# A change to a kernel

A Trainium2 kernel in raw Bass. Each change is traced through the code before it is run; then its result is given, and at the end why.

## The inputs

From the reference program:

~~~python
kernel_name = 'mk_macaron_d4_jaxref_r8_d0d5e8'
~~~

The reference program's inputs, by name, type and shape:

~~~text
L0_attn_src: float32 [16, 256, 128]
L0_attn_Wq: float32 [128, 128]
L0_attn_bq: float32 [128]
L0_attn_Wk: float32 [128, 128]
L0_attn_bk: float32 [128]
L0_attn_Wv: float32 [128, 128]
L0_attn_bv: float32 [128]
L0_attn_Wo: float32 [128, 128]
L0_attn_bo: float32 [128]
L0_ffn_wg: float32 [64, 128]
L0_ffn_shared_w1: float32 [768, 128]
L0_ffn_shared_w2: float32 [128, 384]
L0_ffn_expert_w1: float32 [64, 768, 128]
L0_ffn_expert_w2: float32 [64, 128, 384]
L1_attn_in_W: float32 [128, 128]
L1_attn_in_b: float32 [128]
L1_attn_log_dt: float32 [128]
L1_attn_C: float32 [128, 32, 2]
L1_attn_log_A_real: float32 [128, 32]
L1_attn_A_imag: float32 [128, 32]
L1_attn_D_skip: float32 [128]
L1_attn_glu_W: float32 [256, 128]
L1_attn_glu_b: float32 [256]
L1_attn_out_W: float32 [128, 128]
L1_attn_out_b: float32 [128]
L1_ffn_U1: float32 [128, 32]
L1_ffn_V1: float32 [32, 512]
L1_ffn_b1: float32 [512]
L1_ffn_U2: float32 [512, 32]
L1_ffn_V2: float32 [32, 128]
L1_ffn_b2: float32 [128]
L2_attn_Wq: float32 [128, 128]
L2_attn_Wk: float32 [128, 128]
L2_attn_Wv: float32 [128, 128]
L2_attn_Wo: float32 [128, 128]
L2_attn_global_token_indices: int32 [16]
L2_ffn_W1: float32 [512, 128]
L2_ffn_b1: float32 [512]
L2_ffn_W2: float32 [128, 512]
L2_ffn_b2: float32 [128]
L3_attn_ln_w: float32 [128]
L3_attn_ln_b: float32 [128]
L3_attn_in_proj_w: float32 [512, 128]
L3_attn_conv_w: float32 [256, 1, 4]
L3_attn_conv_b: float32 [256]
L3_attn_x_proj_w: float32 [40, 256]
L3_attn_dt_proj_w: float32 [256, 8]
L3_attn_dt_proj_b: float32 [256]
L3_attn_A_log: float32 [256, 16]
L3_attn_D: float32 [256]
L3_attn_out_proj_w: float32 [128, 256]
L3_ffn_qw: float32 [128, 128]
L3_ffn_qb: float32 [128]
L3_ffn_kw: float32 [128, 32]
L3_ffn_kb: float32 [32]
L3_ffn_vw: float32 [128, 32]
L3_ffn_vb: float32 [32]
L3_ffn_ow: float32 [128, 128]
L3_ffn_ob: float32 [128]
L3_ffn_gate_w: float32 [128, 8]
L3_ffn_w1: float32 [8, 128, 256]
L3_ffn_w2: float32 [8, 256, 128]
L3_ffn_norm1_w: float32 [128]
L3_ffn_norm2_w: float32 [128]
~~~

## The kernel

This version passes the check below. Parts that the changes do not touch are left out, as marked.

~~~python
from contextlib import ExitStack
import concourse.bass as bass
from concourse import mybir
F32 = mybir.dt.float32
BF16 = mybir.dt.bfloat16
U32 = mybir.dt.uint32
I32 = mybir.dt.int32
ALU = mybir.AluOpType
ACT = mybir.ActivationFunctionType
AX_X = mybir.AxisListType.X
P = 128
D = 128
TOKENS = 4096
SEQ = 256
TILES = TOKENS // P
TPG = 4
GROUPS = TILES // TPG
GT = TPG * P
# ... lines 19 to 27 left out
class Phase:
# ... lines 29 to 37 left out
    def sb(self, name, shape, dt=F32):
        return self.ctx.enter_context(self.nc.sbuf_tensor(f"{self.name}_{name}", shape, dt))
    def bank(self, name, dt=F32):
        return self.ctx.enter_context(self.nc.psum_tensor(f"{self.name}_{name}", [P, 512], dt))
    def pair(self, name):
        return self.ctx.enter_context(self.nc.psum_tensor(f"{self.name}_{name}", [P, 1024], F32))
    def sem(self, name):
        self.sems.append(self.nc.alloc_semaphore(f"{self.name}_{name}"))
        return self.sems[-1]
# ... lines 47 to 91 left out
class Rsqrt:
    def __init__(self, ph, c, name, n, y=None):
# ... lines 94 to 107 left out
    def pool(self, g, k):
        nc, v, y, t = self.nc, self.v[:, :], self.y[:, :], self.t[:, :]
        g.wait_ge(self.seeded, k + 1)
        for i in range(3):
            n = 11 * k + 4 * i
            if i:
                g.wait_ge(self.newton, n)
            nc.gpsimd.tensor_tensor(t, y, y, ALU.mult).then_inc(self.newton, 1)
            g.wait_ge(self.newton, n + 1)
            nc.gpsimd.tensor_tensor(t, t, v, ALU.mult).then_inc(self.newton, 1)
            hold(g, self.mark, self.newton, n + 2)
            nc.gpsimd.tensor_scalar(t, t, -0.5, 1.5, ALU.mult, ALU.add).then_inc(self.newton, 1)
            g.wait_ge(self.newton, n + 3)
            nc.gpsimd.tensor_tensor(y, y, t, ALU.mult).then_inc(self.newton if i < 2 else self.solved, 1)
    def dve_newton(self, v, k=0):
        nc, w, y, t = self.nc, self.v[:, :], self.y[:, :], self.t[:, :]
        v.wait_ge(self.seeded, k + 1)
        for i in range(3):
            n = 8 * k + 3 * i
            if i:
                v.wait_ge(self.newton, n)
            nc.vector.tensor_tensor(t, y, y, ALU.mult).then_inc(self.newton, 1)
            v.wait_ge(self.newton, n + 1)
            nc.vector.scalar_tensor_tensor(out=t, in0=t, scalar=-0.5, in1=w, op0=ALU.mult, op1=ALU.mult).then_inc(self.newton, 1)
            v.wait_ge(self.newton, n + 2)
            nc.vector.scalar_tensor_tensor(out=y, in0=t, scalar=1.5, in1=y, op0=ALU.add, op1=ALU.mult
                                           ).then_inc(self.newton if i < 2 else self.solved, 1)
# ... lines 135 to 167 left out
    def pool(self, g):
        self.rsqrt.pool(g, 0)
# ... lines 170 to 198 left out
    def pool(self, g, part):
        if self.rsqrt[part] is not None:
            self.rsqrt[part].pool(g, 0)
    def wait(self, eng, last):
        part = self.part(last)
# ... lines 204 to 217 left out
    def __init__(self, ph, c, x, perm=None, norm=True, late=False):
# ... lines 219 to 223 left out
        self.bank = ph.bank("front")
# ... lines 225 to 270 left out
        made, out = ph.sem("made"), ph.sem("converted")
# ... lines 272 to 335 left out
class Ternary:
    MAGIC = 1.5 * 2.0 ** 23
    MADE = 12
    def __init__(self, nc, ctx):
        self.nc, self.made = nc, False
# ... lines 341 to 343 left out
        self.tmp, self.part, self.scale = ph.sb("t_tmp", [P, 512]), ph.sb("t_part", [P, 2]), ph.sb("t_scale", [P, 2])
        self.weights, self.steps, self.sums = (ph.sem(x) for x in ("t_weights", "t_steps", "t_sums"))
        self.made = True
    def sp(self, sp, w):
        for dst, src in ((self.w1, "L2_ffn_W1"), (self.w2, "L2_ffn_W2")):
# ... lines 349 to 353 left out
        V, tmp, part, steps = self.nc.vector, self.tmp, self.part, self.steps
# ... lines 355 to 388 left out
def lowrank_ffn(nc, c, name, w):
    with Phase(nc, name) as ph:
# ... lines 391 to 400 left out
        (weights, others, half, biased, p_done, pT_ready, h_done, gelu_done, q_done, qT_ready, o_done, o_free) = (
            ph.sem(s) for s in ("weights", "others", "half", "biased", "p_done", "pT_ready", "h_done", "gelu_done", "q_done",
                                "qT_ready", "o_done", "o_free"))
# ... lines 404 to 436 left out
        def _(v):
            def rest(k):
# ... lines 439 to 457 left out
        def _(a):
            def gelu(k):
# ... lines 460 to 464 left out
                for f in range(4):
                    nc.scalar.activation(hT[k % 2][:, f, :], hb[f][:, :], ACT.Gelu_apprx_tanh,
                                         bias=b1[:, f:f + 1]).then_inc(gelu_done, 1)
# ... lines 468 to 532 left out
def ternary_ffn(nc, c, name, w):
    with Phase(nc, name) as ph:
# ... lines 535 to 543 left out
        weights, half, biased, h_done, gelu_done, o_done, o_free = (
            ph.sem(s) for s in ("weights", "half", "biased", "h_done", "gelu_done", "o_done", "o_free"))
# ... lines 546 to 583 left out
        def _(a):
            def gelu(k, p, fs):
                for f in fs:
                    a.wait_ge(h_done, 4 * k + f + 1)
                    nc.scalar.activation(hT[p][:, f, :], hb[f][:, :], ACT.Gelu,
                                         bias=b1[:, f:f + 1]).then_inc(gelu_done, 1)
# ... lines 590 to 639 left out
class RoutingApart:
    E, K, CAP = 8, 2, 1280
    DEPTH, LATE = 4, 4
# ... lines 643 to 645 left out
        self.nc, self.c, self.m, self.source, self.bank = ph.nc, c, m, source, bank
# ... lines 647 to 657 left out
        self.before = [ph.sb(f"before{i}", [P, TPG, E], BF16) for i in range(2)]
# ... lines 659 to 672 left out
        return sum(self.group(a, 5) is not None or self.ranked(a) is not None for a in range(b))
# ... lines 674 to 705 left out
    def pool(self, g, b, step_done):
        if self.group(b, 4) is not None:
            self.pool_row(g, self.group(b, 4))
        tiles = self.tiles(b)
        for k, (n, t) in enumerate(tiles):
            if t == 0:
                self.pool_begin(g, n)
            if b < self.paced_until:
                g.wait_ge(step_done, 16 * b + (7 + 5 * k if len(tiles) == 2 else 4 + 3 * k))
            self.pool_tile(g, n, t)
            if t == TPG - 1:
                self.pool_end(g, n)
# ... lines 718 to 738 left out
        V, k, E, K = self.nc.vector, self.passes(b), self.E, self.K
# ... lines 740 to 753 left out
        V = self.nc.vector
# ... lines 755 to 764 left out
        V, u, E, K = self.nc.vector, n % 2, self.E, self.K
# ... lines 766 to 782 left out
        V, u, E = self.nc.vector, n % self.DEPTH, self.E
# ... lines 784 to 853 left out
class FullAttention:
    NB, SUBS, LEAD, NX = 16, 8, 14, 7
    DK = 8
    def __init__(self, ph, c, wq, wk, wv, wo, bq=None, bk=None, bv=None, bo=None, addend=None, kept=None):
        def ring(name, n, shape, dt=F32):
            return [ph.sb(f"{name}{i}", shape, dt) for i in range(n)]
        self.nc, self.c, self.ph = ph.nc, c, ph
# ... lines 861 to 883 left out
            ph.sem(s) for s in ("made", "shift_ready", "rows", "xb_ready", "turned", "xnT_ready", "qk_done",
                                "qkT_ready", "qk_in", "v_done", "v_ready"))
# ... lines 886 to 956 left out
    def pool(self, g, more=None):
        for b in self.blocks():
            if self.xb is not None and self.real(b + 4):
                self.pool_residual(g, b + 4)
            if b == -4:
                self.norms.pool(g, 1)
            if more:
                more(b)
            if self.kept is not None and self.real(b):
                for f in range(16 * b, 16 * b + 16):
                    self.pool_cut(g, f)
# ... lines 968 to 1024 left out
    def dve_values(self, v, n):
# ... lines 1026 to 1031 left out
        src = self.pb[:, 0:2 * P].rearrange("p (a q i d) -> p a q i d", q=2, i=4, d=8)
# ... lines 1033 to 1087 left out
    def act_normal(self, a, n):
# ... lines 1089 to 1091 left out
        for t in range(2 * n, 2 * n + 2):
            self.nc.scalar.activation(self.xn[n % 2][:, t % 2, :], self.c.x[:, t, :], ACT.Identity,
                                      bias=self.shift[:, t:t + 1], scale=self.norms.y[:, t:t + 1]
# ... lines 1095 to 1296 left out
    def pe(self, pe, weights, others=None):
# ... lines 1298 to 1332 left out
W_KZ = 383
class StateKernel:
    N, M = 32, 32
    PI = 3.141592653589793
# ... lines 1337 to 1339 left out
    MAGIC = 1.5 * 2.0 ** 23
    def __init__(self, ph, w, kz):
        self.nc, self.w, self.kz = ph.nc, w, kz
        N, M = self.N, self.M
# ... lines 1344 to 1355 left out
        self.loaded, self.placed, self.step, self.to_act, self.from_act, self.stored = (
            ph.sem(f"kz_{s}") for s in ("loaded", "placed", "step", "to_act", "from_act", "stored"))
    def sp_load(self, sp):
        for dst, src in ((self.ldt, "log_dt"), (self.cc, "C"), (self.lar, "log_A_real"), (self.ai, "A_imag"),
                         (self.dsk, "D_skip")):
# ... lines 1361 to 1365 left out
    def pool(self, g):
        self.nc.gpsimd.iota(self.mi[:, 0:16], pattern=[[1, 16]], base=0, channel_multiplier=0).then_inc(self.placed, 1)
        self.nc.gpsimd.iota(self.mi[:, 16:32], pattern=[[16, 16]], base=0, channel_multiplier=0
                            ).then_inc(self.placed, 1)
# ... lines 1370 to 1381 left out
    def steps(self, v):
        V, N, M, PI, MAGIC = self.nc.vector, self.N, self.M, self.PI, self.MAGIC
# ... lines 1384 to 1411 left out
        for part in (self.C1, self.C2, self.C3):
# ... lines 1413 to 1417 left out
        link(V.scalar_tensor_tensor(out=turns[:, :, :], in0=argi[:, :, :], scalar=-1.0, in1=argi[:, :, :],
                                    op0=ALU.mult, op1=ALU.min))
# ... lines 1420 to 1482 left out
class Routing:
    E, K, CAP, F = 64, 8, 160, 3
    DEPTH = 8
# ... lines 1486 to 1488 left out
    def __init__(self, ph, c, m, front, logits, hidden, out, kept=GROUPS):
# ... lines 1490 to 1504 left out
        self.before = [ph.sb(f"before{i}", [P, TPG, E], BF16) for i in range(2)]
# ... lines 1506 to 1522 left out
        for dst, src in ((self.w1, "L0_ffn_shared_w1"), (self.w2, "L0_ffn_shared_w2")):
# ... lines 1524 to 1594 left out
        V, u = self.nc.vector, n % 2
# ... lines 1596 to 1613 left out
        V, u, E = self.nc.vector, n % self.DEPTH, self.E
# ... lines 1615 to 1620 left out
        V, u, E = self.nc.vector, n % self.DEPTH, self.E
        v.wait_ge(self.ranked, n + 1)
        r3 = self.rank.rearrange("p (t e) -> p t e", t=TPG)
        V.scalar_tensor_tensor(out=self.valid[:, :, :], in0=r3, scalar=float(self.CAP), in1=self.mask[:, :, :],
                               op0=ALU.is_lt, op1=ALU.mult)
# ... lines 1626 to 1719 left out
class BlockAttention:
# ... lines 1721 to 1743 left out
            ph.sem(s) for s in ("made", "rows", "xb_ready", "turned", "xnT_ready", "qk_done",
                                "qkT_ready", "v_done", "v_ready"))
# ... lines 1746 to 1780 left out
    def pool(self, g, others):
        self.norms.pool(g, 0)
        self.pool_setup(g)
        self.norms.pool(g, 1)
        g.wait_ge(*others)
        for b in self.steps():
            for n in (range(2) if b == -5 else (b + 6,)):
                if self.real(n):
                    self.pool_residual(g, n)
            if self.group(b, 6) is not None:
                self.r.pool_send(g, self.group(b, 6))
# ... lines 1792 to 1890 left out
        A, c = self.nc.scalar, self.c
# ... lines 1892 to 1901 left out
    def act_queries_keys(self, a, n):
# ... lines 1903 to 1905 left out
        for x, (bias, s) in enumerate(((self.bq, self.DK ** -0.5), (self.bk, 1.0))):
            self.nc.scalar.activation(self.qkT[n % 2][:, x, :], self.fb[:, 2 * P * x:2 * P * x + 2 * P], ACT.Identity,
                                      bias=bias[:, 0:1], scale=s).then_inc(self.qkT_ready, 1)
# ... lines 1909 to 2105 left out
        weights, others, ready = ph.sem("weights"), ph.sem("others"), ph.sem("ready")
# ... lines 2107 to 2140 left out
class WindowMask:
    HALF, NG = 32, 16
    STEPS = 5 + NG + 2 * 7
    def __init__(self, nc, ctx):
        self.nc, self.made = nc, False
        self.addend = ctx.enter_context(nc.sbuf_tensor("addend", [P, 2, SEQ], F32))
        self.kept = ctx.enter_context(nc.sbuf_tensor("kept", [P, 2, SEQ], I32))
    def within(self, ph):
        NG = self.NG
# ... lines 2150 to 2155 left out
        self.made = True
    def sp(self, sp, w):
        sp.dma_start(self.gi[:, :], w["L2_attn_global_token_indices"][0, :].partition_broadcast(P)).then_inc(self.tokens, 16)
    def pool(self):
        self.nc.gpsimd.iota(self.posi[:, :], pattern=[[P, 2]], base=0, channel_multiplier=1).then_inc(self.placed, 1)
        self.nc.gpsimd.iota(self.cposi, pattern=[[1, SEQ]], base=0, channel_multiplier=0).then_inc(self.placed, 1)
# ... lines 2162 to 2197 left out
        weights = ph.sem("weights")
# ... lines 2199 to 2236 left out
class Mixture:
    def __init__(self, nc, ctx, name, E):
# ... lines 2239 to 2247 left out
        self.rows_cleared, self.tables_cleared = (
            ctx.enter_context(nc.semaphore(f"{name}_{n}_cleared")) for n in ("rows", "tables"))
# ... lines 2250 to 2358 left out
        self.loaded = [ph.sem(f"loaded{i}") for i in range(places)]
# ... lines 2360 to 2368 left out
def experts(nc, c, name, w, m, mats, E, C1, KC, A, gated, sub=SUB, U=4, unroll=None):
    rows, tables, apart = m.rows, m.tables, m.apart
    with Phase(nc, name) as ph:
        R = m.R
        S = A * sub
# ... lines 2374 to 2387 left out
        loaded = [ph.sem(f"loaded{i}") for i in range(U)]
# ... lines 2389 to 2392 left out
        V = unroll or U
# ... lines 2394 to 2398 left out
        def _(sp):
            def load(i, u):
# ... lines 2401 to 2405 left out
                sp.dma_start(row[p][:, :, :], rows[bass.ds(S * n, S), :].rearrange("(a p) r -> p a r", p=sub)
                             ).then_inc(loaded[p], 16)
# ... lines 2408 to 2413 left out
        def _(pe):
# ... lines 2415 to 2419 left out
            def turn(i, u, n):
                pe.wait_ge(loaded[u % U], 16 * use(i, u))
# ... lines 2422 to 2426 left out
            def hidden(i, u, n):
                p = u % 2
                pe.wait_ge(xe_ready, n + 1)
                if not stay:
                    pe.wait_ge(mats.loaded[u % U], mats.LOADED * use(i, u))
# ... lines 2432 to 2457 left out
        def _(a_):
            def copy(i, u, n):
                a_.wait_ge(turned, n + 1)
                nc.scalar.activation(xeT[u % 2][:, :], xb[:, 0:S], ACT.Copy).then_inc(xe_ready, 1)
            def bend(i, u, n):
                p = u % 2
                a_.wait_ge(h_done, n + 1)
                if gated:
                    nc.scalar.activation(sT[p][:, :], hb[p][1][:, 0:KC * S], ACT.Silu).then_inc(s_ready, 1)
# ... lines 2467 to 2478 left out
        def _(v):
            def step(at):
# ... lines 2481 to 2490 left out
                v.wait_ge(loaded[u % U], 16 * use(i, u))
# ... lines 2492 to 2522 left out
def combine(nc, c, name, tables):
    with Phase(nc, name) as ph:
        DEPTH = 4
        acc = [ph.sb(f"acc{i}", [P, TABLES, GT]) for i in range(DEPTH)]
        s01 = [ph.sb(f"s01{i}", [P, GT]) for i in range(2)]
        loaded = [ph.sem(f"loaded{i}") for i in range(DEPTH)]
# ... lines 2529 to 2532 left out
        def _(sp):
            def load(i, u):
# ... lines 2535 to 2537 left out
                for t in range(TABLES):
                    sp.dma_start(acc[u][:, t, :].rearrange("p (t d) -> p t d", t=TPG),
                                 tables[t][bass.ds(GT * k, GT), :].rearrange("(t p) d -> p t d", p=P)
                                 ).then_inc(loaded[u], 16)
# ... lines 2542 to 2550 left out
        def _(v):
            def sums(i, u, k):
                if not isinstance(k, int) or k >= 2:
                    v.wait_ge(applied, k - 1)
                v.wait_ge(loaded[u], 16 * TABLES * (i + 1))
# ... lines 2556 to 2576 left out
def combine_normed(nc, c, name, m, source, norm, w, out=None):
    with Phase(nc, name) as ph:
        HALF = GROUPS // 2
        both = [ph.sb(f"both{k}", [P, TPG, 2, D]) for k in range(GROUPS)]
# ... lines 2581 to 2584 left out
        loaded = [ph.sem(f"loaded{k}") for k in range(GROUPS)]
        weights, added, summed, squared, scaled, weighed = (
            ph.sem(s) for s in ("weights", "added", "summed", "squared", "scaled", "weighed"))
# ... lines 2588 to 2590 left out
        def _(sp):
            for k in range(GROUPS):
                sp.dma_start(both[k][:, :, :, :], m.all_tables[2 * GT * k:2 * GT * (k + 1), :].rearrange(
                    "(t p j) d -> p t j d", p=P, j=2)).then_inc(loaded[k], 16)
# ... lines 2595 to 2603 left out
        def _(a):
# ... lines 2605 to 2613 left out
            for k in range(GROUPS):
# ... lines 2615 to 2621 left out
                ins.then_inc(scaled, 1)
# ... lines 2623 to 2627 left out
        def _(v):
# ... lines 2629 to 2631 left out
            def apply(k):
                v.wait_ge(scaled, k + 1)
                xt, st = tiles4(c.x, k), tiles4(source, k)
                nc.vector.tensor_tensor(st, st, nw[:, :].unsqueeze(1).to_broadcast([P, TPG, D]), ALU.mult).then_inc(weighed, 1)
# ... lines 2636 to 2638 left out
            for k in range(GROUPS):
                v.wait_ge(loaded[k], 16)
# ... lines 2641 to 2668 left out
def gqa_moe(nc, c, name, w, out=None):
    m = c.mixtures[name]
    with ExitStack() as ctx:
        src = ctx.enter_context(nc.sbuf_tensor(name + "_src", [P, TILES, D], F32))
# ... lines 2673 to 2677 left out
def grouped_attention(nc, c, name, w, src, m, mats):
    with Phase(nc, name) as ph:
# ... lines 2680 to 2688 left out
        weights, others, ready, squared = (ph.sem(n) for n in ("weights", "others", "ready", "squared"))
# ... lines 2690 to 2694 left out
        def _(sp):
            for dst, s in ((bq, "qb"), (bk, "kb"), (wq, "qw"), (wk, "kw")):
                sp.dma_start(dst[:], w["L3_ffn_" + s]).then_inc(weights, 16)
            for dst, s in ((wv, "vw"), (wo, "ow")):
                sp.dma_start(dst[:], w["L3_ffn_" + s]).then_inc(others, 16)
# ... lines 2700 to 2720 left out
        def _(v):
# ... lines 2722 to 2736 left out
            def scale(n):
                r, k = of(n)
                v.wait_ge(r.solved, k + 1)
                for t in range(2):
                    nc.vector.scalar_tensor_tensor(out=src[:, 2 * n + t:2 * n + t + 1, :],
                                                   in0=sg[n % 2][:, t:t + 1, :], scalar=r.y[:, t:t + 1],
                                                   in1=nw[:, :].unsqueeze(1), op0=ALU.mult, op1=ALU.mult
                                                   ).then_inc(at.r.scaled, 1)
# ... lines 2745 to 2771 left out
class Convolution:
    CH, RING = 8, 12
    CHUNKS = D // CH
    def __init__(self, ph, kz):
# ... lines 2776 to 2779 left out
        self.loaded = [ph.sem(f"loaded{i}") for i in range(self.CHUNKS)]
    def load(self, sp, s):
        src = self.kz[self.CH * s:self.CH * s + self.CH, 0:1]
        src = bass.AP(tensor=src.tensor, offset=src.offset, ap=[[1, P], [W_KZ, self.CH], [1, SEQ]])
        sp.dma_start(self.top[s % self.RING][:, :, :], src).then_inc(self.loaded[s], 16)
# ... lines 2785 to 2812 left out
def s4d_input(nc, c, name, w, cv):
    with Phase(nc, name) as ph:
        win, bin_, bo = ph.sb("win", [P, D]), ph.sb("bin", [P, D]), ph.sb("bo", [P, D])
        fr = Front(ph, c, c.x, perm=c.mirror)
        ub = [ph.bank(f"u{i}") for i in range(2)]
        weights, u_done, u_ready, x_ready, blank = (
            ph.sem(s) for s in ("weights", "u_done", "u_ready", "x_ready", "blank"))
        block = ph.block()
        @block.sync
        def _(sp):
            sp.dma_start(win[:, :], w["L1_attn_in_W"]).then_inc(weights, 16)
            for dst, src in ((bin_, "in_b"), (bo, "out_b")):
                sp.dma_start(dst[:, :], w["L1_attn_" + src][0, :].partition_broadcast(P)).then_inc(weights, 16)
# ... lines 2826 to 2828 left out
        def _(g):
# ... lines 2830 to 2832 left out
            for k in range(GROUPS):
                g.wait_ge(fr.rows_ready, TPG * (k + 1))
                xt = tiles4(c.x, k)
                nc.gpsimd.tensor_tensor(xt, xt, bo[:, :].unsqueeze(1).to_broadcast([P, TPG, D]), ALU.add
                                        ).then_inc(blank, 1)
        @block.vector
        def _(v):
            def residual(k):
                v.wait_ge(blank, k + 2)
                xt = tiles4(c.x, k)
                nc.vector.tensor_tensor(xt, xt, fr.xn[k % 2][:, :, :], ALU.add).then_inc(x_ready, 1)
            def inputs(k):
                v.wait_ge(u_done, k + 1)
                nc.vector.tensor_tensor(
                    cv.u[:, :, 16:48].rearrange("p d (q m) -> p m q d", q=2)[:, 2 * k:2 * k + 2, :, :],
                    ub[k % 2][:, :].rearrange("p (m q d) -> p m q d", m=2, q=2),
                    bin_[:, :].unsqueeze(1).unsqueeze(1).to_broadcast([P, 2, 2, D]), ALU.add).then_inc(u_ready, 1)
            fr.dve_start(v)
            for k in range(-2, GROUPS):
# ... lines 2852 to 2855 left out
                if 0 <= k + 1 < GROUPS:
                    residual(k + 1)
                if k == 0:
                    v.wait_ge(weights, 48)
                if k >= 0:
                    inputs(k)
# ... lines 2862 to 2866 left out
        def _(pe):
            def products(k):
# ... lines 2869 to 2873 left out
                for t in range(TPG):
                    m = nc.tensor.matmul(ub[k % 2][:, t * D:(t + 1) * D], fr.xnT[k % 2][:, t * P:(t + 1) * P], win[:, :],
# ... lines 2876 to 2882 left out
def s4d_mix(nc, c, name, w, cv):
    with Phase(nc, name) as ph:
        wg, wo, bg = ph.sb("wg", [P, 2 * D]), ph.sb("wo", [P, D]), ph.sb("bg", [P, 2])
        yb = [ph.bank(f"y{i}") for i in range(2)]
        DEPTH = 4
        ys = [ph.sb(f"ys{i}", [P, 4, P]) for i in range(DEPTH)]
        sg, vT = ([ph.sb(f"{n}{i}", [P, GT]) for i in range(2)] for n in ("sg", "vT"))
        zb, ob = [[ph.bank(f"z{i}{j}") for j in range(2)] for i in range(2)], [ph.bank(f"o{i}") for i in range(2)]
        moved = [ph.sem(f"moved{i}") for i in range(DEPTH)]
        weights, y_done, y_ready, z_done, sg_ready, v_ready, o_done, o_free = (
            ph.sem(s) for s in ("weights", "y_done", "y_ready", "z_done", "sg_ready", "v_ready", "o_done", "o_free"))
# ... lines 2894 to 2905 left out
        def _(sp):
            for dst, src in ((wg, "glu_W"), (wo, "out_W"), (bg, "glu_b")):
                sp.dma_start(dst[:], w["L1_attn_" + src]).then_inc(weights, 16)
# ... lines 2909 to 2944 left out
        def _(a):
            for n in range(BANKS):
# ... lines 2947 to 2949 left out
                nc.scalar.activation(ys[n % DEPTH][:, :, :].rearrange("p g t -> p (g t)"), yb[n % 2][:, :], ACT.Gelu
# ... lines 2951 to 2957 left out
            for k in range(GROUPS):
                a.wait_ge(z_done, k + 1)
                nc.scalar.activation(sg[k % 2][:, :], zb[k % 2][1][:, :], ACT.Sigmoid, bias=bg[:, 1:2]
                                     ).then_inc(sg_ready, 1)
        @block.tensor
        def _(pe):
            def convolve(n):
                if n >= 2:
                    pe.wait_ge(y_ready, n - 1)
                for g in range(4):
                    if g % 2 == 0:
                        pe.wait_ge(cv.loaded[2 * n + g // 2], 16)
                    for part in range(2):
                        for j in range(4):
                            ch = 16 * n + 4 * g + j
                            top = cv.top[ch // cv.CH % cv.RING][:, ch % cv.CH, :]
                            m = nc.tensor.matmul(yb[n % 2][32 * j:32 * j + 32, g * P:(g + 1) * P],
# ... lines 2975 to 3003 left out
def mamba(nc, c, name, w):
    c.carried.take()
    with Phase(nc, name + "m") as ph:
        CC, N, RK = 2, 16, 8
        STEPS = GROUPS * N
        SPG = GT // SEQ
        QUARTER = N // 4
        EDGE = 1e30
        edges = (slice(SEQ, SEQ + 1), slice(0, GT, SEQ))
        def rows_of(n, shape=None, dt=F32):
            return [ph.sb(f"{n}{i}", shape or [P, GT], dt) for i in range(2)]
        win, xpw, dtw, wo = ph.sb("win", [P, 512]), ph.sb("xpw", [P, CC, P]), ph.sb("dtw", [RK, 256]), ph.sb(
# ... lines 3016 to 3022 stand in the diff
        rs = [Rsqrt(ph, c, f"ln{i}", 2 * (b - a)) for i, (a, b) in enumerate(spans)]
        gain, shift, shift2 = (ph.sb(n, [P, TILES]) for n in ("gain", "shift", "shift2"))
        xn, xnT = rows_of("xn", [P, TPG, D]), rows_of("xnT")
        xpad = rows_of("xpad", [P, SPG, SEQ + 3])
        ra, ve, yT = rows_of("ra"), rows_of("ve"), rows_of("yT")
        zs, xs, dl = ([rows_of(f"{n}{j}") for j in range(CC)] for n in ("zs", "xs", "dl"))
        DB, HH = 4, 3
        du = rows_of("du", [P, CC, GT])
        db, hh, hc = ([ph.sb(f"{n}{i}", [P, CC * GT]) for i in range(r)] for n, r in (("db", DB), ("hh", HH), ("hc", 2)))
        bs = [ph.sb(f"bs{q}", [P, QUARTER, GT]) for q in range(4)]
        dbc, rest, parts = ph.sb("dbc", [P, GT]), ph.sb("rest", [P, GT]), rows_of("parts", None, BF16)
        b_rows = [nc.dram_tensor(f"{name}_b{i}", (N, GT), F32, kind="Internal").ap() for i in range(2)]
        mb, cbk = ph.bank("misc"), ph.bank("c")
        dA = [ph.pair(f"dA{i}") for i in range(2)]
        yb = [ph.bank(f"y{i}") for i in range(CC)]
# ... lines 3038 to 3045 stand in the diff
            ph.sem(s) for s in ("xz_done", "xz_read", "conv_done", "conv_read", "silu_z", "xs_ready", "dbc_done",
                                "dbc_ready", "dt_done", "dt_read"))
        exped, soft, split, rest_ready, parts_ready, stored, dl_ready, du_ready, edge = (
            ph.sem(s) for s in ("exped", "soft", "split", "rest_ready", "parts_ready", "stored", "dl_ready", "du_ready",
                                "edge"))
        loaded = [ph.sem(f"loaded{q}") for q in range(4)]
        db_ready, dA_ready, h_ready, c_done, hc_ready, summed, yy, y_ready, o_done, o_free = (
            ph.sem(s) for s in ("db_ready", "dA_ready", "h_ready", "c_done", "hc_ready", "summed", "yy", "y_ready", "o_done",
                                "o_free"))
        nx = Following(ph, c, FOLLOWING[:2], 2 * TPG)
# ... lines 3056 to 3062 stand in the diff
            for k in range(GROUPS):
                sp.wait_ge(dbc_ready, k + 1)
                if k >= 2:
                    for q in range(4):
                        sp.wait_ge(loaded[q], 16 * (k - 1))
                sp.dma_start(b_rows[k % 2], dbc[32:32 + N, :]).then_inc(stored, 16)
# ... lines 3069 to 3075 stand in the diff
        def _(g):
            G = nc.gpsimd
            def split_rows(k, q):
                if q == 0:
                    hold(g, c.mark_g, dbc_ready, k + 1)
                    G.tensor_copy(parts[k % 2][:, :], dbc[:, :]).then_inc(split, 1)
                    g.wait_ge(split, 2 * k + 1)
                    G.tensor_tensor(rest[:, :], dbc[:, :], parts[k % 2][:, :], ALU.subtract).then_inc(rest_ready, 1)
                else:
                    g.wait_ge(split, 2 * k + 2)
                    G.tensor_tensor(rest[:, :], rest[:, :], parts[k % 2][:, :], ALU.subtract).then_inc(rest_ready, 1)
            def step_sizes(k):
                for j in range(CC):
                    g.wait_ge(soft, CC * k + j + 1)
                    G.tensor_tensor(dl[j][k % 2][:, :], ra[j][:, :], ve[j][:, :], ALU.add).then_inc(dl_ready, 1)
            def steps_by_inputs(k):
                for j in range(CC):
                    g.wait_ge(dl_ready, CC * k + j + 1)
                    G.tensor_tensor(du[k % 2][:, j, :], dl[j][k % 2][:, :], xs[j][k % 2][:, :], ALU.mult
                                    ).then_inc(du_ready, 1)
                for j in range(CC):
                    hold(g, c.mark_g, du_ready, CC * k + j + 1)
# ... lines 3098 to 3106 stand in the diff
                G.tensor_tensor(db[n % DB][:, :].rearrange("p (j t) -> p j t", j=CC), du[k % 2][:, :, :],
                                bs[s // QUARTER][:, s % QUARTER, :].unsqueeze(1).to_broadcast([P, CC, GT]), ALU.mult
                                ).then_inc(db_ready, 1)
            def gate_output(k):
                for j in range(CC):
                    g.wait_ge(yy, CC * k + j + 1)
# ... lines 3113 to 3128 stand in the diff
                    inputs(n + 1)
                if s == 2 and k >= 1:
                    gate_output(k - 1)
                if k + 1 < GROUPS:
                    if s in (9, 11):
# ... lines 3134 to 3141 left out
        def _(a):
            A = nc.scalar
            def rows(k, tiles=range(TPG)):
                part = min(k, 1)
                lo, hi = spans[part]
                a.wait_ge(scaled, 3 * (part + 1))
                if k >= 2:
                    a.wait_ge(turned, k - 1)
                for t in [TPG * k + i for i in tiles]:
                    at = hi - lo + t - lo
                    A.activation(xn[k % 2][:, t % TPG, :], c.x[:, t, :], ACT.Identity, bias=shift2[:, t:t + 1],
                                 scale=rs[part].y[:, at:at + 1]).then_inc(rows_ready, 1)
            def turned_rows(k):
                a.wait_ge(turned, k + 1)
                A.activation(xnT[k % 2][:, :], mb[:, :], ACT.Identity, bias=lnb[:, 0:1], scale=lnw[:, 0:1]
                             ).then_inc(xnT_ready, 1)
            def residual(k, tiles=range(TPG)):
                a.wait_ge(rows_ready, TPG * (k + 1))
                for t in [TPG * k + i for i in tiles]:
                    m = A.activation(c.x[:, t, :], c.x[:, t, :], ACT.Identity, bias=shift[:, t:t + 1],
                                     scale=gain[:, t:t + 1])
                if TPG - 1 in tiles:
                    m.then_inc(x_ready, 1)
            def read_xz(k, j):
                a.wait_ge(xz_done, 4 * k + j + 1)
                bank = mb[:, :] if k else first_xz[j]
                if j < CC:
                    dst, src = xpad[j][:, :, 3:], bank.rearrange("p (s l) -> p s l", s=SPG)
                else:
                    dst, src = zs[j - CC][k % 2][:, :], mb[:, :]
                    if k >= 2:
                        a.wait_ge(y_ready, CC * (k - 1))
                A.activation(dst, src, ACT.Copy).then_inc(xz_read, 1)
            def first_silus():
# ... lines 3176 to 3190 stand in the diff
                a.wait_ge(conv_read, k)
                A.activation(xs[0][k % 2][:, :], xs[0][k % 2][:, :], ACT.Silu).then_inc(xs_ready, 1)
                a.wait_ge(conv_done, CC * k + 2)
                A.activation(xs[1][k % 2][:, :], mb[:, :], ACT.Silu, bias=cb[:, 1:2]).then_inc(xs_ready, 1)
                A.preload_act_table_set("natural_log_exp_and_others")
            def read_dbc(k):
# ... lines 3197 to 3199 left out
                A.activation(dbc[:, :], mb[:, :], ACT.Copy).then_inc(dbc_ready, 1)
            def next_part(k, q):
                a.wait_ge(rest_ready, 2 * k + q)
                A.activation(parts[k % 2][32 * q + 32:P, :], rest[32 * q + 32:P, :], ACT.Copy
                             ).then_inc(split if q == 1 else parts_ready, 1)
# ... lines 3205 to 3211 stand in the diff
                    a.wait_ge(dt_read, CC * k + j + 1)
                    A.activation(ve[j][:, :], ve[j][:, :], ACT.Exp, scale=-1.0).then_inc(exped, 1)
                for j in range(CC):
                    a.wait_ge(exped, CC * k + j + 1)
# ... lines 3216 to 3257 stand in the diff
                    if s == 6:
                        read_conv(k + 1)
                    if s == 8:
                        silus(k + 1)
                    if s == 9:
# ... lines 3263 to 3265 left out
                    if s == 11:
                        next_part(k + 1, 1)
                    if s == 12:
                        softplus(k + 1)
                    if s == 13:
                        next_part(k + 1, 2)
                    if s in (4, 5, 7, 15):
                        residual(k + 1, [(4, 5, 7, 15).index(s)])
# ... lines 3274 to 3279 left out
        def _(v):
            V = nc.vector
            def statistics(part):
# ... lines 3283 to 3286 left out
                for t in range(lo, hi):
                    V.bn_aggr(mv[:, t, :], st[:, t, :]).then_inc(moments, 1)
                v.wait_ge(moments, hi)
                V.tensor_scalar(var[part][:, 0, :], mv[:, lo:hi, 1], LN_EPS, None, ALU.add).then_inc(variances, 1)
                V.tensor_scalar(var[part][:, 1, :], mv[:, lo:hi, 1], 1.0 + LN_EPS, LN_EPS * LN_EPS, ALU.mult, ALU.add
# ... lines 3292 to 3297 stand in the diff
                v.wait_ge(rs[part].solved, 1)
                y = rs[part].y
                V.scalar_tensor_tensor(out=shift2[:, lo:hi], in0=mv[:, lo:hi, 0], scalar=-1.0, in1=y[:, n:2 * n],
                                       op0=ALU.mult, op1=ALU.mult).then_inc(scaled, 1)
                V.scalar_tensor_tensor(out=shift[:, lo:hi], in0=mv[:, lo:hi, 0], scalar=-1.0, in1=y[:, 0:n],
                                       op0=ALU.mult, op1=ALU.mult).then_inc(scaled, 1)
# ... lines 3304 to 3310 stand in the diff
                                     ).then_inc(h_ready, 1)
            def outputs(n):
                v.wait_ge(h_ready, n + 1)
                v.wait_ge(c_done, n + 1)
                if n >= 2:
                    v.wait_ge(summed, CC * (n - 1))
                V.tensor_tensor(hc[n % 2][:, :].rearrange("p (j t) -> p j t", j=CC),
                                hh[n % HH][:, :].rearrange("p (j t) -> p j t", j=CC),
                                cbk[:, :].unsqueeze(1).to_broadcast([P, CC, GT]), ALU.mult).then_inc(hc_ready, 1)
            def gather(k):
                v.wait_ge(summed, N * CC * (k + 1))
                if k:
                    v.wait_ge(o_free, k)
                for j in range(CC):
                    V.scalar_tensor_tensor(out=yT[j][:, :], in0=xs[j][k % 2][:, :], scalar=dd[:, j:j + 1], in1=yb[j][:, :],
# ... lines 3326 to 3330 left out
                V.tensor_tensor(xt, xt, mb[:, :].rearrange("p (t d) -> p t d", t=TPG), ALU.add).then_inc(o_free, 1)
            statistics(0)
            scales(0)
            statistics(1)
            scales(1)
# ... lines 3336 to 3350 stand in the diff
                if n + 1 < STEPS:
                    scan(n + 1)
                if s == 0 and k >= 1:
                    gather(k - 1)
# ... lines 3355 to 3363 left out
        @block.tensor
        def _(pe):
            T = nc.tensor
            def turn(k):
# ... lines 3368 to 3373 stand in the diff
                    m = T.transpose(mb[:, t * P:(t + 1) * P], xn[k % 2][:, t, :], c.ident[:, :])
                m.then_inc(turned, 1)
            def xz(k, j):
                if j == 0:
                    pe.wait_ge(xnT_ready, k + 1)
                elif k:
                    pe.wait_ge(xz_read, 4 * k + j - CC)
                bank = mb[:, :] if k else first_xz[j]
                T.matmul(bank, win[:, j * P:(j + 1) * P], xnT[k % 2][:, :], start=True, stop=True
                         ).then_inc(xz_done, 1)
            def convolve(k, j, places):
# ... lines 3385 to 3390 left out
                for q in places:
                    m = T.matmul(out, taps[:, j, q, :], xpad[j][:, :, q:q + SEQ], start=(q == 0), stop=(q == 3))
# ... lines 3393 to 3399 left out
            def dt(k, j):
                pe.wait_ge(dbc_ready, k + 1)
                if j and k:
                    pe.wait_ge(dt_read, CC * k + 1)
                bank = mb[:, :] if k else first_dt[j]
                T.matmul(bank, dtw[:, j * P:(j + 1) * P], dbc[0:RK, :], start=True, stop=True).then_inc(dt_done, 1)
            def spread_c(n):
                k, s = divmod(n, N)
                if s == 0:
                    pe.wait_ge(parts_ready, k + 1)
                if n:
                    pe.wait_ge(hc_ready, n)
                T.matmul(cbk[:, :], sel[:, s, :], parts[k % 2][:, :], start=True, stop=True).then_inc(c_done, 1)
            def accumulate(n, j):
                k, s = divmod(n, N)
# ... lines 3415 to 3417 left out
                T.matmul(yb[j][:, :], c.ident[:, :], hc[n % 2][:, halves[j]], start=(s == 0), stop=(s == N - 1)
                         ).then_inc(summed, 1)
            def output(k):
                pe.wait_ge(y_ready, CC * (k + 1))
                pe.wait_ge(dt_read, CC * min(k + 3, GROUPS))
                if k:
                    pe.wait_ge(o_free, k)
                for t in range(TPG):
                    for j in range(CC):
# ... lines 3427 to 3448 stand in the diff
                    spread_c(n + 1)
                for j in range(CC):
                    accumulate(n, j)
                if k + 1 < GROUPS:
                    if s in (0, 1, 2, 3):
                        xz(k + 1, s)
# ... lines 3455 to 3487 left out
def program(nc, w, out, which=range(11)):
    Phase.left = []
    with ExitStack() as ctx:
        c = Consts()
        def sb(name, shape, dt=F32):
            return ctx.enter_context(nc.sbuf_tensor(name, shape, dt))
        c.x = sb("x_state", [P, TILES, D])
        c.ident, c.mirror, c.ones = (sb(n, [P, P]) for n in ("ident", "mirror", "ones"))
        c.mark_v, c.mark_g, c.mark_a, c.mark_p = (
            ctx.enter_context(nc.semaphore(f"mark_{n}")) for n in ("vector", "gpsimd", "scalar", "tensor"))
# ... lines 3498 to 3526 left out
def layouts(a):
# ... lines 3528 to 3548 left out
    plan = {
# ... lines 3550 to 3563 left out
        "L3_attn_conv_w": lambda m: m.reshape(2, P, 4).transpose(1, 0, 2), "L3_attn_conv_b": cols,
# ... lines 3565 to 3575 left out
def kernel(**inputs):
# ... lines 3577 to 3581 left out
    for name, a in layouts(inputs).items():
# ... lines 3583 to 3588 left out
~~~

## The check

Each version is built for the chip and then run in the instruction-level simulator with its race detector on. The run must end, and the outputs must be finite and agree with the reference within bounds. A version can fail by a data race, a semaphore race, a deadlock, NaN or inf, wrong values, a read of memory that it has not written, or a refusal by the build. The simulator fills memory that was never written with NaN and refuses most reads of bytes that still belong to an earlier tile.

## Change 1, to the kernel above

~~~diff
--- before.py
+++ after.py
@@ -3016,7 +3016,7 @@
             "wo", [P, CC, D])
         lnw, lnb, cw, cb = ph.sb("lnw", [P, 1]), ph.sb("lnb", [P, 1]), ph.sb("cw", [P, CC, 4]), ph.sb("cb", [P, CC])
         dtb, al, dd = ph.sb("dtb", [P, CC]), ph.sb("al", [P, CC, N]), ph.sb("dd", [P, CC])
-        self_, sel, taps = ph.sb("self", [P, N, P]), ph.sb("sel", [P, N, P], BF16), ph.sb("taps", [P, CC, 4, P])
+        sel, taps = ph.sb("sel", [P, N, P], BF16), ph.sb("taps", [P, CC, 4, P])
         st, mv = ph.sb("st", [P, TILES, 6]), ph.sb("mv", [P, TILES, 2])
         spans = ((0, TPG), (TPG, TILES))
         var = [ph.sb(f"var{i}", [P, 2, b - a]) for i, (a, b) in enumerate(spans)]
@@ -3038,8 +3038,10 @@
         halves = [slice(j * GT, (j + 1) * GT) for j in range(CC)]
         first_xz, first_conv, first_dt = (mb[:, :], dA[1][:, halves[1]], yb[0][:, :], yb[1][:, :]), (
             mb[:, :], dA[1][:, halves[0]]), (mb[:, :], cbk[:, :])
-        weights, made, padded, selected, turned_taps, rates, negated = (
-            ph.sem(s) for s in ("weights", "made", "padded", "selected", "turned_taps", "rates", "negated"))
+        weights, taps_in, made, padded, turned_taps, rates, negated, relued, first_db, z_read = (
+            ph.sem(s) for s in ("weights", "taps_in", "made", "padded", "turned_taps", "rates", "negated", "relued", "first_db",
+                                "z_read"))
+        WEIGHTS = 160
         stats, moments, variances, scaled, rows_ready, turned, xnT_ready, x_ready = (
             ph.sem(s) for s in ("stats", "moments", "variances", "scaled", "rows_ready", "turned", "xnT_ready", "x_ready"))
         xz_done, xz_read, conv_done, conv_read, silu_z, xs_ready, dbc_done, dbc_ready, dt_done, dt_read = (
@@ -3056,7 +3058,8 @@
         block = ph.block()
         @block.sync
         def _(sp):
-            for dst, src in ((lnw, "ln_w"), (lnb, "ln_b"), (win, "in_proj_w"), (cw, "conv_w"), (cb, "conv_b"),
+            sp.dma_start(cw[:], w["L3_attn_conv_w"]).then_inc(taps_in, 16)
+            for dst, src in ((lnw, "ln_w"), (lnb, "ln_b"), (win, "in_proj_w"), (cb, "conv_b"),
                              (xpw, "x_proj_w"), (dtw, "dt_proj_w"), (dtb, "dt_proj_b"), (al, "A_log"), (dd, "D"),
                              (wo, "out_proj_w")):
                 sp.dma_start(dst[:], w["L3_attn_" + src]).then_inc(weights, 16)
@@ -3069,7 +3072,7 @@
                 sp.wait_ge(stored, 16 * (k + 1))
                 for q in range(4):
                     if k >= 1:
-                        sp.wait_ge(db_ready, N * (k - 1) + QUARTER * (q + 1))
+                        sp.wait_ge(db_ready, N * (k - 1) + QUARTER * (q + 1) - 1)
                     sp.dma_start(bs[q][:, :, :], b_rows[k % 2][QUARTER * q:QUARTER * (q + 1), :].partition_broadcast(P)
                                  ).then_inc(loaded[q], 16)
         @block.gpsimd
@@ -3098,9 +3101,9 @@
                     G.memset(dl[j][k % 2][:, edges[j]], EDGE).then_inc(edge, 1)
             def inputs(n):
                 k, s = divmod(n, N)
-                if n == 0:
+                if n == 1:
                     g.wait_ge(du_ready, CC)
-                if s % QUARTER == 0:
+                if s % QUARTER == 0 or n == 1:
                     g.wait_ge(loaded[s // QUARTER], 16 * (k + 1))
                 if n >= DB:
                     g.wait_ge(h_ready, n - DB + 1)
@@ -3113,16 +3116,15 @@
                     G.tensor_tensor(yT[j][:, :], yT[j][:, :], zs[j][k % 2][:, :], ALU.mult).then_inc(y_ready, 1)
             for i in range(CC):
                 G.memset(xpad[i][:, :, 0:3], 0.0).then_inc(padded, 1)
-            G.memset(self_[:, :, :], 0.0).then_inc(made, 1)
-            rs[0].pool(g, 0)
+            g.wait_ge(scaled, 3)
+            G.memset(sel[:, :, :], 0.0).then_inc(made, 1)
             for q in range(1, 4):
                 g.wait_ge(made, q)
-                G.affine_select(out=self_[:, :, :], in_=self_[:, :, :], compare_op=ALU.not_equal, fill=1.0,
+                G.affine_select(out=sel[:, :, :], in_=sel[:, :, :], compare_op=ALU.not_equal, fill=1.0,
                                 base=-32 * q - N, pattern=[[-1, N], [0, P]], channel_multiplier=1).then_inc(made, 1)
             rs[1].pool(g, 0)
             split_rows(0, 0)
             split_rows(0, 1)
-            inputs(0)
             for n in range(STEPS):
                 k, s = divmod(n, N)
                 if n + 1 < STEPS:
@@ -3176,15 +3178,19 @@
                 for j in range(CC):
                     a.wait_ge(conv_done, j + 1)
                     A.activation(xs[j][0][:, :], first_conv[j], ACT.Silu, bias=cb[:, j:j + 1]).then_inc(xs_ready, 1)
-                for j in range(CC):
-                    a.wait_ge(xz_done, CC + j + 1)
-                    A.activation(zs[j][0][:, :], yb[j][:, :], ACT.Silu).then_inc(silu_z, 1)
+            def first_z(j):
+                a.wait_ge(xz_done, CC + j + 1)
+                A.activation(zs[j][0][:, :], yb[j][:, :], ACT.Copy).then_inc(z_read, 1)
             def read_conv(k):
                 a.wait_ge(conv_done, CC * k + 1)
                 if k >= 2:
                     a.wait_ge(yy, CC * (k - 1))
                 A.activation(xs[0][k % 2][:, :], mb[:, :], ACT.Identity, bias=cb[:, 0:1]).then_inc(conv_read, 1)
             def silus(k):
+                if k == 1:
+                    a.wait_ge(z_read, CC)
+                    for j in range(CC):
+                        A.activation(zs[j][0][:, :], zs[j][0][:, :], ACT.Silu).then_inc(silu_z, 1)
                 a.wait_ge(xz_read, 4 * k + 4 - CC)
                 for j in range(CC):
                     A.activation(zs[j][k % 2][:, :], zs[j][k % 2][:, :], ACT.Silu).then_inc(silu_z, 1)
@@ -3205,7 +3211,8 @@
             def read_dt(k, j):
                 a.wait_ge(dt_done, CC * k + j + 1)
                 bank = mb[:, :] if k else first_dt[j]
-                A.activation(ra[j][:, :], bank, ACT.Relu, bias=dtb[:, j:j + 1])
+                if k:
+                    A.activation(ra[j][:, :], bank, ACT.Relu, bias=dtb[:, j:j + 1])
                 A.activation(ve[j][:, :], bank, ACT.Abs, bias=dtb[:, j:j + 1]).then_inc(dt_read, 1)
             def softplus(k):
                 for j in range(CC):
@@ -3216,42 +3223,47 @@
                     A.activation(ve[j][:, :], ve[j][:, :], ACT.Ln, bias=1.0).then_inc(soft, 1)
             def decays(n):
                 k, s = divmod(n, N)
-                if s == 0:
+                if s == 0 and k:
                     a.wait_ge(edge, CC * (k + 1))
                 if n >= 2:
                     a.wait_ge(h_ready, n - 1)
                 for j in range(CC):
+                    if n == 0:
+                        a.wait_ge(edge, j + 1)
                     A.activation(dA[n % 2][:, halves[j]], dl[j][k % 2][:, :], ACT.Exp, scale=al[:, j, s:s + 1]
                                  ).then_inc(dA_ready, 1)
-            a.wait_ge(weights, 176)
+            A.preload_act_table(ACT.Silu)
+            a.wait_ge(taps_in, 16)
             for j in range(CC):
                 for q in range(4):
                     m = A.activation(taps[:, j, q, :], c.ident[:, :], ACT.Copy, scale=cw[:, j, q:q + 1])
             m.then_inc(turned_taps, 1)
             rows(0)
+            a.wait_ge(weights, WEIGHTS)
             turned_rows(0)
             a.wait_ge(padded, CC)
             for j in range(CC):
                 read_xz(0, j)
-            a.wait_ge(made, 4)
-            A.activation(sel[:, :, :], self_[:, :, :], ACT.Copy).then_inc(selected, 1)
             first_silus()
+            A.preload_act_table_set("natural_log_exp_and_others")
+            A.activation(al[:, :, :], al[:, :, :], ACT.Exp).then_inc(rates, 1)
             read_dbc(0)
+            first_z(0)
             read_dt(0, 0)
             read_dt(0, 1)
-            A.activation(al[:, :, :], al[:, :, :], ACT.Exp).then_inc(rates, 1)
             softplus(0)
-            next_part(0, 1)
-            next_part(0, 2)
             a.wait_ge(negated, 1)
             decays(0)
+            decays(1)
+            first_z(1)
             rows(1)
             turned_rows(1)
-            residual(0)
             for n in range(STEPS):
                 k, s = divmod(n, N)
-                if n + 1 < STEPS:
+                if 1 <= n < STEPS - 1:
                     decays(n + 1)
+                if n == 14:
+                    residual(0)
                 if k + 1 < GROUPS:
                     if s in (1, 2, 3, 4):
                         read_xz(k + 1, s - 1)
@@ -3292,6 +3304,8 @@
                                 ).then_inc(variances, 1)
                 v.wait_ge(variances, 2 * (part + 1))
                 rs[part].dve(v, var[part][:, :, :].rearrange("p i t -> p (i t)"), 0, 1.0, 0.0)
+                if part == 0:
+                    rs[0].dve_newton(v)
             def scales(part):
                 lo, hi = spans[part]
                 n = hi - lo
@@ -3304,7 +3318,10 @@
                 V.tensor_scalar(gain[:, lo:hi], y[:, 0:n], 1.0, None, ALU.add).then_inc(scaled, 1)
             def scan(n):
                 v.wait_ge(dA_ready, CC * (n + 1))
-                v.wait_ge(db_ready, n + 1)
+                if n == 0:
+                    v.wait_ge(first_db, 1)
+                else:
+                    v.wait_ge(db_ready, n)
                 if n >= HH:
                     v.wait_ge(hc_ready, n - HH + 1)
                 V.tensor_tensor_scan(hh[n % HH][:, :], dA[n % 2][:, :], db[n % DB][:, :], 0.0, ALU.mult, ALU.add
@@ -3336,15 +3353,23 @@
             v.wait_ge(rates, 1)
             V.tensor_scalar(al[:, :, :], al[:, :, :], -1.0, None, ALU.mult).then_inc(negated, 1)
             for j in range(CC):
+                v.wait_ge(dt_done, j + 1)
+                V.tensor_scalar(ra[j][:, :], first_dt[j], dtb[:, j:j + 1], 0.0, ALU.add, ALU.max).then_inc(relued, 1)
+            for q in (1, 2):
+                v.wait_ge(rest_ready, q)
+                V.tensor_copy(parts[0][32 * q + 32:P, :], rest[32 * q + 32:P, :]).then_inc(split if q == 1 else parts_ready, 1)
+            for j in range(CC):
                 v.wait_ge(soft, j + 1)
+                v.wait_ge(relued, j + 1)
                 V.tensor_tensor(dl[j][0][:, :], ra[j][:, :], ve[j][:, :], ALU.add).then_inc(dl_ready, 1)
-            for j in range(CC):
                 v.wait_ge(dl_ready, j + 1)
                 v.wait_ge(xs_ready, j + 1)
                 V.tensor_tensor(du[0][:, j, :], dl[j][0][:, :], xs[j][0][:, :], ALU.mult).then_inc(du_ready, 1)
-            for j in range(CC):
                 v.wait_ge(du_ready, j + 1)
                 V.memset(dl[j][0][:, edges[j]], EDGE).then_inc(edge, 1)
+            v.wait_ge(loaded[0], 16)
+            V.tensor_tensor(db[0][:, :].rearrange("p (j t) -> p j t", j=CC), du[0][:, :, :],
+                            bs[0][:, 0, :].unsqueeze(1).to_broadcast([P, CC, GT]), ALU.mult).then_inc(first_db, 1)
             scan(0)
             for n in range(STEPS):
                 k, s = divmod(n, N)
@@ -3368,6 +3393,8 @@
                 pe.wait_ge(rows_ready, TPG * (k + 1))
                 if k >= 1:
                     pe.wait_ge(dt_read, CC * k)
+                if k == 1:
+                    pe.wait_ge(relued, 1)
                 if k >= 3:
                     pe.wait_ge(o_free, k - 2)
                 for t in range(TPG):
@@ -3427,22 +3454,24 @@
                         m = T.matmul(mb[:, t * D:(t + 1) * D], yT[j][:, t * P:(t + 1) * P], wo[:, j, :],
                                      start=(j == 0), stop=(j == CC - 1))
                 m.then_inc(o_done, 1)
-            pe.wait_ge(weights, 176)
             turn(0)
+            pe.wait_ge(weights, WEIGHTS)
             for j in range(CC):
                 xz(0, j)
             pe.wait_ge(turned_taps, 1)
             for j in range(CC):
                 convolve(0, j, range(4))
-            for j in range(CC):
-                xz(0, CC + j)
             x_proj(0)
+            xz(0, CC)
             dt(0, 0)
             dt(0, 1)
+            xz(0, CC + 1)
+            pe.wait_ge(made, 4)
+            pe.wait_ge(relued, CC)
+            pe.wait_ge(dt_read, CC)
+            spread_c(0)
             turn(1)
-            pe.wait_ge(selected, 1)
-            spread_c(0)
-            pe.wait_ge(silu_z, CC)
+            pe.wait_ge(z_read, CC)
             for n in range(STEPS):
                 k, s = divmod(n, N)
                 if n + 1 < STEPS:
~~~

### Trace

1. Hunks in order.
   - `self_` is dropped; `sel` stays BF16.
   - Semaphores: `selected` goes; `taps_in`, `relued`, `first_db`, `z_read` come; `WEIGHTS = 160`.
   - SP: `cw` is loaded on `taps_in`; the `bs` reuse wait drops by 1.
   - Pool: `inputs(0)` goes, `sel` is built in place, and `rs[0].pool` is replaced by `rs[0].dve_newton(v)`.
   - ACT: `first_z` copies `yb`, with its Silu in `silus(1)`; Relu for k=0 goes; `decays(1)` and `residual(0)` move.
   - DVE: Relu for k=0, the two `parts` copies and the first `db` are added.
   - PE: a new prologue order and new waits.

2. Weights. The remaining loads are lnw, lnb, win, cb, xpw, dtw, dtb, al, dd, wo: ten, so 160. ACT forms taps after `a.wait_ge(taps_in, 16)` and needs lnw/lnb only at `turned_rows(0)`, behind `WEIGHTS`. DVE's new read of `dtb` sits behind `dt_done`, which PE produces after its own wait for 160. No printed line still waits for 176.

3. Newton on DVE. With k=0, `newton` climbs 1,2,3, then the wait is n=3, and it goes on 4,5,6 and 7,8; the last multiply raises `solved` to 1. `scales(0)` waits `solved` 1. The Pool no longer touches rs[0], so the counts have one producer. Every in-place read of `t` and `y` has a wait before it.

4. `sel`. Pool waits `scaled` 3, which `scales(0)` raises with no help from Pool. Memset gives `made` 1, and the three selects wait 1, 2, 3 and reach 4. PE waits `made` 4 before `spread_c(0)`. The old ACT copy and `selected` are replaced by that wait. SBUF use falls by 8 KiB per partition.

5. Prologue banks on PE: `mb` holds turn(0), xz(0,0), conv 0, x_proj and dt(0,0) in turn. xz(0,2) now writes yb[0] after x_proj, and xz(0,3) writes yb[1] after dt(0,1). Their done counts are 3 and 4, matching `CC + j + 1` in `first_z`. ACT's `first_z(0)` stands before `read_dt(0,0)`; PE's xz(0,CC) has no wait that needs ACT beyond x_proj's, so no cycle arises. `accumulate` first writes yb after `pe.wait_ge(z_read, CC)`.

6. Can `spread_c(0)` overwrite cbk while dt(0,1) is still being read? Readers are DVE's Relu and ACT's Abs. PE waits `relued` 2 and `dt_read` 2 first. For `mb`, turn(1) waits `dt_read` 2 and `relued` 1. Both are covered.

7. Do the two readers collide with one another? ACT's `ACT.Abs` waits `dt_done` j+1; DVE's `V.tensor_scalar(ra[j][:, :], first_dt[j], ...)` waits the same value. Nothing orders them, and the bank is the same: `mb` for j=0, cbk for j=1. The Trainium skill's PSUM page states that ScalarE-read with VectorE-read on one bank × quadrant raises PSUM_COLLISION on the chip. As memory contents go, two reads commute and neither loses data in a model that follows values. Whether the check's detector counts unordered reads as a bank conflict is not decided by a printed line. This stays as the main open risk.

8. Parts. Pool's copy makes `split` 1, its subtract `rest_ready` 1; DVE's copy of partitions 64..127 makes `split` 2; Pool's second subtract makes `rest_ready` 2; DVE's copy of 96..127 makes `parts_ready` 1. The totals equal the old ones, so ACT's `rest_ready` 3 at k=1 is right. Rest is next rewritten behind `dbc_ready` 2, which ACT issues after `h_ready` waits that follow DVE's copies.

9. dl, du, edge on DVE. For each j: `soft` and `relued`, then dl, du, memset. ACT at n=0 waits `edge` 1 then 2. The memset waits `du_ready` j+1, so du has read dl. ACT needs soft done first, and DVE's earlier waits need Pool, ACT's `rates` and `dbc_ready`, and PE's `dt_done`, all raised before `decays(0)`. No deadlock.

10. First db. DVE waits `loaded[0]` 16 and writes db[0]; `scan(0)` waits `first_db`. Pool's inputs(1) gives `db_ready` 1, and scan(1) waits 1; scan(127) waits 127, the total. Pool at n=1 waits `du_ready` 2 and `loaded[0]` 16. At n=4 db[0] is rewritten after `h_ready` 1.

11. bs reuse at k=1, q=0: SP waits `db_ready` 3, which is inputs 1 to 3. DVE's read of row 0 is not in that count. It is ordered through `dbc_ready` 2: ACT's decays(2) waits `h_ready` 1, after scan(0), before it reads dbc for k=1. At k=2, q=0 the wait is 19, inputs 1..19, correct.

12. decays(1) writes dA[1], earlier first_xz[1] and first_conv[1]. ACT read both; `edge` depends on `xs_ready`, so those reads ended. In the loop `1 <= n` starts at decays(2), so none is repeated or skipped; the last is decays(127) at n=126.

13. Deferred Silu of zs[j][0]. `gate_output(0)` waits only `yy`, and PE's `silu_z` wait is gone. Is the Silu ordered? It runs on ACT at n=8; gather(0) follows scan(17), which needs `dA_ready` 36 from later ACT work in a strict FIFO queue. `yy` comes after that, so Pool sees it. `silu_z` still totals 4 after silus(1).

14. residual(0) at n=14 raises `x_ready` to 1 before residual(1) raises it to 2 at n=15. gather(0) runs only at n=16, and rows(0) read c.x earlier on ACT. The wait inside the left-out lines near the final add is unseen, but its count is unchanged.

15. Operands: tensor_scalar has one PSUM input, a [P,1] pointer and an immediate. `parts` copies start at 64 and 96 on both sides. `preload_act_table` is not defined in the printed lines; it is left open.

16. Counts, buffer reuse and waits close. The riskiest access is the unordered pair of PSUM reads in step 7; later writers are held by `pe.wait_ge(relued, CC)` and `pe.wait_ge(dt_read, CC)`, which protects the values, but no line separates the readers. The forecast is a pass, with a reported bank conflict as the chief alternative.

Verdict before the run: it passes the check (chance of passing: 66 in 100).

### Result

The version failed with a data race.

~~~text
PsumBankConflict: PSUM bank conflict (core 0): Activation READ(l3am_misc) and the earlier DVE READ(l3am_misc) both use PSUM bank 0, partitions 0-31, and nothing orders them: the earlier instruction is DVE instruction #4539 and engine Activation is only synchronized with DVE instructions through #4473.
Prior Instruction I-28142 : DVE TensorScalarPtr wait:S[l3am_dt_done]>=1 out=[dt.float32@l3am_ra0_set:[[512, 128], [1, 512]]] in=[dt.float32@l3am_misc_set:[[512, 128], [1, 512]], dt.float32@l3am_dtb_set:[[2, 128], [1, 1]], 0] op0=AluOpType.add reverse0=False op1=AluOpType.max reverse1=False apply_transpose=False is_tensor_scalar_addr=False is_scalar_tensor_tensor=False is_tensor_tensor_scan=False negate_second_output=False  update:S[l3am_relued]++1
Current Instruction I-27176 : ACT Activation wait:S[l3am_dt_done]>=1 out=[dt.float32@l3am_ve0_set:[[512, 128], [1, 512]]] in=[dt.float32@l3am_misc_set:[[512, 128], [1, 512]], dt.float32@l3am_dtb_set:[[2, 128], [1, 1]], 1, 0] func=ActivationFunctionType.Abs  update:S[l3am_dt_read]++1
~~~

## Trying a fix

Step 7 found this: I-28142 (DVE, relued) and I-27176 (ACT Abs, dt_read) both wait only for l3am_dt_done 1 and read l3am_misc; cbk repeats the pair at j=1. DVE must wait for dt_read j+1, which neither blocks ACT nor leaves dt_done uncovered.

~~~diff
--- before.py
+++ after.py
@@ -3354,5 +3354,5 @@
             V.tensor_scalar(al[:, :, :], al[:, :, :], -1.0, None, ALU.mult).then_inc(negated, 1)
             for j in range(CC):
-                v.wait_ge(dt_done, j + 1)
+                v.wait_ge(dt_read, j + 1)
                 V.tensor_scalar(ra[j][:, :], first_dt[j], dtb[:, j:j + 1], 0.0, ALU.add, ALU.max).then_inc(relued, 1)
             for q in (1, 2):
~~~

Each DVE read now follows ACT's Abs on the same bank, and through it the matmul, for both j. ACT reaches those Abs instructions without needing relued, and PE needs neither reader before dt(0,1), so no cycle arises. ACT alone raises dt_read, and no count changes. The remaining risk is a conflict that the first stop hid, such as in the moved yb copies or the deferred Silu; the recounted waits cover those. Chance of passing: 85 in 100.

The patched version passed the check.

The run confirms that one changed wait is enough for the simulator's check; the patched version was not run on a chip. The patch cures the fault and gives up the overlap of the two reads on each bank. "DVE must wait for dt_read j+1" is too strong: for k=0, ACT could wait for `relued` before each Abs instead. DVE's Relu waits for `rates`, which ACT raises earlier, and for PE's `dt_done`, which needs only `read_dbc(0)` and work before it from ACT.

## Why change 1 failed

Two engines may not access one PSUM bank × quadrant with nothing ordering them, reads against reads included; the message and the Trainium skill's PSUM page both state it. A common wait on the producing matmul orders each reader after PE and neither after the other. Before the change ACT issued both Relu and Abs, so one engine did both reads and its own queue kept them apart.

A chip would be at risk too (not run): the PSUM page measured `PSUM_COLLISION` and mostly wrong data where such reads overlap, and both reads here wait for the same `dt_done` value.

The trace in hindsight. Step 7 found the exact pair and kept it as the main open risk, but left it undecided, and step 16 still forecast a pass: "Whether the check's detector counts unordered reads as a bank conflict is not decided by a printed line." The check names a data race among the failures, and the PSUM page includes reads against reads. The step cited that page's error but did not heed its measurement that colliding reads get wrong data, so "two reads commute" was assumed.

Step 16 repeated the mistake: `pe.wait_ge(relued, CC)` and `pe.wait_ge(dt_read, CC)` hold off later writers, but they do not protect the values that overlapping readers receive.

Asking which engine had issued each read before the change would have shown that the old order was lost with the move. The `cbk` pair that step 7 also named is closed in the patched version by the same wait. The counts in steps 8 and 10 hold on recounting.

To carry over. When an operation on a PSUM bank moves to another engine, check that every access to the same bank and quadrant that stays on another engine is ordered with it. A shared wait on the producing matmul does not order two readers, and reads against reads count too.
